# A change to a kernel

A Trainium2 kernel in Tile for eight cores. Each change is traced through the code before it is run; then its result is given, and at the end why.

## The inputs

From the reference program:

~~~python
kernel_name = 'mk_xattn_ffn_d1_seqx_r4_1f0990'
~~~

The reference program's inputs, by name, type and shape, before any split over the cores:

~~~text
x: bfloat16 [16, 256, 512]
ctx_2048: bfloat16 [16, 256, 512]
L0_xattn_Wq: bfloat16 [512, 512]
L0_xattn_bq: bfloat16 [512]
L0_xattn_Wk: bfloat16 [512, 512]
L0_xattn_bk: bfloat16 [512]
L0_xattn_Wv: bfloat16 [512, 512]
L0_xattn_bv: bfloat16 [512]
L0_xattn_Wo: bfloat16 [512, 512]
L0_xattn_bo: bfloat16 [512]
L0_ffn_gate_weight: bfloat16 [8, 512]
L0_ffn_gate_up_weights: bfloat16 [8, 704, 512]
L0_ffn_down_weights: bfloat16 [8, 512, 352]
L0_ffn_shared_gate_up: bfloat16 [1408, 512]
L0_ffn_shared_down: bfloat16 [512, 704]
~~~

## The kernel

This version passes the check below.

~~~python
import concourse.bass as bass
import concourse.tile as tile
from concourse import mybir
from concourse.masks import make_identity
BF = mybir.dt.bfloat16
F32 = mybir.dt.float32
U32 = mybir.dt.uint32
ALU = mybir.AluOpType
ACTF = mybir.ActivationFunctionType
AX = mybir.AxisListType
R8 = ("core_a", "core_b", "hbm")
GROUPS = [list(range(8))]
NEG = -1.0e30
CAP = 128
NS = 8 * CAP
def input_shard_spec():
    return {
        "x": (R8, None, None),
        "ctx_2048": (R8, None, None),
        "L0_ffn_gate_up_weights": (R8, None, None),
        "L0_ffn_down_weights": (R8, None, None),
        "L0_ffn_shared_gate_up": (R8, None),
        "L0_ffn_shared_down": (R8, None),
    }
def kernel(tc, ins, outs):
    nc = tc.nc
    out = outs[0]
    D = 512
    x_d = ins["x"][:, :, :].rearrange("a s d -> (a s) d").rearrange("(t p) d -> p t d", p=128)
    c_d = ins["ctx_2048"][:, :, :].rearrange("a s d -> (a s) d").rearrange("(t p) d -> p t d", p=128)
    xs = [nc.dram_tensor("xs_scratch%d" % b, [NS, D], BF) for b in range(2)]
    ys = [nc.dram_tensor("ys_scratch%d" % b, [NS, D], BF) for b in range(2)]
    from contextlib import ExitStack
    with ExitStack() as es:
        const = es.enter_context(tc.sbuf_pool(name="const", bufs=1))
        wts = es.enter_context(tc.sbuf_pool(name="wts", bufs=1))
        sml = es.enter_context(tc.sbuf_pool(name="sml", bufs=2))
        psp = es.enter_context(tc.psum_pool(name="ps", bufs=2))
        work_cm = tc.sbuf_pool(name="work", bufs=2)
        work = work_cm.__enter__()
        early_cm = tc.sbuf_pool(name="early", bufs=1)
        early = early_cm.__enter__()
        big_cm = tc.psum_pool(name="psbig", bufs=1)
        bigp = big_cm.__enter__()
        ident = const.tile([128, 128], BF, name="ident")
        make_identity(nc, ident[:])
        ctx_sb = wts.tile([128, 4, D], BF, name="ctx_sb", tag="cx")
        x_sb = wts.tile([128, 4, D], BF, name="x_sb", tag="xx")
        wn = {n: early.tile([128, 4, D], BF, name="wn_" + n, tag="wn", bufs=3) for n in "kqvo"}
        dn_w = early.tile([128, 4, D], BF, name="dn_n", tag="wn", bufs=3)
        dn_n = dn_w[:].rearrange("p a b -> p (a b)")[:, 0:4 * 352].rearrange("p (c f) -> p c f", c=4)
        wsrc = {n: ins["L0_xattn_W" + n][:, :].rearrange("(c p) d -> p c d", p=128) for n in "kvqo"}
        gu_n = wts.tile([128, 6, D], BF, name="gu_n", tag="gs")
        sgu_n = early.tile([128, 2, D], BF, name="sgu_n")
        sd_n = early.tile([64, 704], BF, name="sd_n")
        gw_n = early.tile([8, D], BF, name="gw_n")
        brow = early.tile([128, 3, D], BF, name="brow")
        bo_bc = early.tile([128, D], BF, name="bo_bc")
        nc.vector.memset(brow[:], 0.0)
        sgu_src = ins["L0_ffn_shared_gate_up"]
        gu_src = ins["L0_ffn_gate_up_weights"]
        nc.sync.dma_start(out=ctx_sb[:, 0:2], in_=c_d[:, 0:2])
        nc.scalar.dma_start(out=wn["k"][:], in_=wsrc["k"])
        nc.sync.dma_start(out=x_sb[:, 0:2], in_=x_d[:, 0:2])
        nc.scalar.dma_start(out=ctx_sb[:, 2:4], in_=c_d[:, 2:4])
        nc.sync.dma_start(out=wn["q"][:], in_=wsrc["q"])
        nc.sync.dma_start(out=brow[0:1, :, :].rearrange("o i d -> o (i d)")[:, 0:512], in_=ins["L0_xattn_bk"][:].rearrange("(o d) -> o d", o=1))
        nc.sync.dma_start(out=brow[0:1, 2, :], in_=ins["L0_xattn_bq"][:].rearrange("(o d) -> o d", o=1))
        nc.sync.dma_start(out=x_sb[:, 2:4], in_=x_d[:, 2:4])
        nc.sync.dma_start(out=wn["v"][:], in_=wsrc["v"])
        nc.sync.dma_start(out=brow[0:1, 1, :], in_=ins["L0_xattn_bv"][:].rearrange("(o d) -> o d", o=1))
        nc.sync.dma_start(out=sgu_n[:, 0, :], in_=sgu_src[0:128, :])
        nc.sync.dma_start(out=sgu_n[0:48, 1, :], in_=sgu_src[128:176, :])
        nc.sync.dma_start(out=gu_n[:, 0:5, :], in_=gu_src[0, 0:640, :].rearrange("(c p) d -> p c d", p=128))
        nc.sync.dma_start(out=gu_n[0:64, 5, :], in_=gu_src[0, 640:704, :])
        nc.sync.dma_start(out=bo_bc[:], in_=ins["L0_xattn_bo"][:].rearrange("(o d) -> o d", o=1).to_broadcast([128, D]))
        nc.sync.dma_start(out=sd_n[:], in_=ins["L0_ffn_shared_down"][:, :])
        nc.sync.dma_start(out=gw_n[:], in_=ins["L0_ffn_gate_weight"][:, :])
        nc.sync.dma_start(out=wn["o"][:], in_=wsrc["o"])
        nc.sync.dma_start(out=dn_n, in_=ins["L0_ffn_down_weights"][0, :, :].rearrange("(c p) f -> p c f", p=128))
        ones = const.tile([128, 128], BF, name="ones")
        nc.vector.memset(ones[:], 1.0)
        mhalf = const.tile([128, 2], F32, name="mhalf")
        nc.vector.memset(mhalf[:], -0.5)
        sel = const.tile([128, 4, 2, 16], BF, name="sel")
        nc.vector.memset(sel[:], 0.0)
        nc.gpsimd.affine_select(out=sel[:], in_=sel[:], pattern=[[0, 4], [-1, 2], [0, 16]],
                                compare_op=ALU.not_equal, fill=1.0, base=0, channel_multiplier=1)
        mneg = const.tile([128, 8, 2, 16], BF, name="mneg")
        nc.vector.memset(mneg[:], NEG)
        nc.gpsimd.affine_select(out=mneg[:], in_=mneg[:], pattern=[[0, 8], [-1, 2], [0, 16]],
                                compare_op=ALU.not_equal, fill=0.0, base=0, channel_multiplier=1)
        zrow = early.tile([128, D], BF, name="zrow")
        nc.vector.memset(zrow[:], 0.0)
        econst = const.tile([128, 2, 8], F32, name="econst")
        nc.vector.memset(econst[:], 2.718281828459045)
        upper = const.tile([128, 128], BF, name="upper")
        iota8 = const.tile([128, 8], F32, name="iota8")
        ebase = const.tile([128, 8], F32, name="ebase")
        def late_consts():
            nc.gpsimd.affine_select(out=upper[:], in_=ones[:], pattern=[[1, 128]],
                                    compare_op=ALU.is_gt, fill=0.0, base=0, channel_multiplier=-1)
            nc.gpsimd.iota(iota8[:], pattern=[[1, 8]], base=0, channel_multiplier=0, allow_small_or_imprecise_dtypes=True)
            nc.gpsimd.iota(ebase[:], pattern=[[CAP, 8]], base=0, channel_multiplier=0, allow_small_or_imprecise_dtypes=True)
        flip = [0]
        def evac(o, i):
            flip[0] ^= 1
            if flip[0]:
                nc.vector.tensor_copy(o, i)
            else:
                nc.scalar.copy(o, i)
        def ln_stats(src, nm):
            st = sml.tile([128, 2, 6], F32, name="st" + nm)
            mv = sml.tile([128, 2, 2], F32, name="mv" + nm)
            rs = sml.tile([128, 2], F32, name="rs" + nm)
            for t in range(2):
                nc.vector.bn_stats(st[:, t], src[:, t])
            for t in range(2):
                nc.vector.bn_aggr(mv[:, t], st[:, t])
            nc.vector.tensor_scalar(out=rs[:], in0=mv[:, :, 1], scalar1=1e-5, scalar2=None, op0=ALU.add)
            nc.gpsimd.tensor_tensor(out=rs[:], in0=rs[:], in1=mhalf[:], op=ALU.pow)
            return mv, rs
        def ln_norm(dst, src, mr):
            mv, rs = mr
            for t in range(2):
                nc.vector.tensor_scalar(out=dst[:, t], in0=src[:, t], scalar1=mv[:, t, 0:1], scalar2=rs[:, t:t + 1],
                                        op0=ALU.subtract, op1=ALU.mult)
        def tok_T(src, dst, b):
            tp = psp.tile([128, 4, 2, 128], BF, name="tp", tag="tp")
            for t in range(2):
                for c in range(4):
                    nc.tensor.transpose(tp[:, c, t, :], src[:, t, c * 128:(c + 1) * 128], ident[:])
            return tp
        def w_T(src, dst):
            for c2 in range(2):
                tp = psp.tile([128, 2, 4, 128], BF, name="tp", tag="tp")
                for c in range(2):
                    for r in range(4):
                        nc.tensor.transpose(tp[:, c, r, :], src[:, r, (c2 * 2 + c) * 128:(c2 * 2 + c + 1) * 128], ident[:])
                (nc.vector.tensor_copy if c2 else nc.scalar.copy)(dst[:, c2 * 2:c2 * 2 + 2, :], tp[:].rearrange("p c r k -> p c (r k)"))
        ctxT = early.tile([128, 4, D], BF, name="ctxT")
        ctxV = {}
        wT = {n: early.tile([128, 4, D], BF, name="wT_" + n, tag="wT", bufs=3) for n in "kqvo"}
        xnT = early.tile([128, 4, D], BF, name="xnT")
        KT = early.tile([128, 4, D], BF, name="KT")
        QT = early.tile([128, 4, D], BF, name="QT")
        V2 = early.tile([128, 4, D], BF, name="V2")
        x1 = wts.tile([128, 4, D], F32, name="x1")
        xn = early.tile([128, 4, D], BF, name="xn")
        def project(n, lhs, bias_idx):
            p = psp.tile([128, D], F32, name="mm", tag="mm")
            for c in range(4):
                nc.tensor.matmul(p[:], lhsT=lhs(c), rhs=wT[n][:, c, :], start=(c == 0), stop=(c == 3 and bias_idx is None))
            if bias_idx is not None:
                nc.tensor.matmul(p[:], lhsT=ones[:], rhs=brow[:, bias_idx, :], start=False, stop=True)
            return p
        def do_K(t):
            p = project("k", lambda c: ctxT[:, c, t * 128:(t + 1) * 128], 0)
            s = work.tile([128, D], BF, name="k_sb", tag="pj", bufs=3)
            nc.scalar.copy(s[:], p[:])
            nc.vector.transpose(KT[:, t, :].rearrange("p (q h) -> p h q", h=16), s[:])
        def do_Q(t):
            p = project("q", lambda c: xnT[:, c, t * 128:(t + 1) * 128], 2)
            s = work.tile([128, D], BF, name="q_sb", tag="pj", bufs=3)
            nc.scalar.copy(s[:], p[:])
            nc.vector.transpose(QT[:, t, :].rearrange("p (q h) -> p h q", h=16), s[:])
        def do_V(t):
            p = project("v", lambda c: ctxV[t // 2][:, c, (t % 2) * 128:(t % 2 + 1) * 128], 1)
            s = work.tile([128, D], BF, name="v_sb", tag="pj", bufs=3)
            nc.scalar.copy(s[:], p[:])
            vt = work.tile([128, D], BF, name="vt", tag="pj", bufs=3)
            nc.vector.transpose(vt[:], s[:])
            nc.vector.transpose(V2[:, t, :], vt[:].rearrange("p (g b s) -> p b s g", g=16, s=2))
        def ctx_T(b):
            tp = tok_T(ctx_sb[:, 2 * b:2 * b + 2], None, b)
            nc.vector.tensor_copy(ctxT[:, :, b * 256:(b + 1) * 256], tp[:].rearrange("p c t k -> p c (t k)"))
            ctxV[b] = early.tile([128, 4, 256], BF, name="ctxV", tag="ctxV", bufs=2)
            for t in range(2):
                nc.scalar.copy(ctxV[b][:, :, t * 128:(t + 1) * 128].rearrange("p c (g j e) -> p c g j e", j=4, g=4),
                               tp[:, :, t, :].rearrange("p c (j g e) -> p c g j e", j=4, g=4))
        def xn_T(b):
            tp = tok_T(xn[:, 2 * b:2 * b + 2], None, b)
            nc.scalar.copy(xnT[:, :, b * 256:(b + 1) * 256], tp[:].rearrange("p c t k -> p c (t k)"))
        S = bigp.tile([128, 4, 2, 256], F32, name="big", tag="big", bufs=1)
        touch = ([], [])
        def on_S(b, ins_, pe):
            for o, ope in touch[1 - b]:
                if not (pe and ope):
                    tc.declare_no_dep(ins_.ins, o.ins, reason="the batches use different halves of the banks")
            touch[b].append((ins_, pe))
        def scores(b):
            for j in range(4):
                m = nc.tensor.matmul(S[:, j, b, :], lhsT=sel[:].rearrange("p c s h -> p (c s h)"),
                                 rhs=mneg[:].rearrange("p b s g -> p (b s g)"), start=True, stop=False, skip_group_check=True)
                on_S(b, m, True)
            for tt in range(2):
                t = b * 2 + tt
                for i in range(4):
                    for c in range(4):
                        for j in range(4):
                            o = (8 * c + 2 * i) * 16
                            m = nc.tensor.matmul(S[32 * c:32 * c + 32, j, b, tt * 128 + i * 32: tt * 128 + i * 32 + 32],
                                             lhsT=QT[32 * j:32 * j + 32, t, o:o + 32], rhs=KT[32 * j:32 * j + 32, t, o:o + 32],
                                             start=False, stop=True, skip_group_check=True,
                                             tile_position=(32 * j, 32 * c))
                            on_S(b, m, True)
        def softmax_a(b):
            Sv = S[:, :, b, :].rearrange("p j (b k) -> p j b k", k=32)
            mx = sml.tile([128, 4, 8], F32, name="mx")
            on_S(b, nc.vector.tensor_reduce(out=mx[:], in_=Sv, axis=AX.X, op=ALU.max), False)
            m = nc.vector.tensor_tensor(out=Sv, in0=Sv, in1=mx[:].unsqueeze(3).to_broadcast([128, 4, 8, 32]), op=ALU.subtract)
            on_S(b, m, False)
            ex = work.tile([128, 4, 8, 32], BF, name="ex", bufs=2)
            on_S(b, nc.scalar.activation(ex[:], Sv, ACTF.Exp), False)
            return ex
        def softmax_b(ex):
            sm = sml.tile([128, 4, 8], F32, name="sm")
            nc.vector.tensor_reduce(out=sm[:], in_=ex[:], axis=AX.X, op=ALU.add)
            nc.vector.reciprocal(sm[:], sm[:])
            nc.vector.tensor_tensor(out=ex[:], in0=ex[:], in1=sm[:].unsqueeze(3).to_broadcast([128, 4, 8, 32]), op=ALU.mult)
        def softmax_c(ex):
            wt_ = work.tile([128, 4, 8, 32], BF, name="wgtT", bufs=1)
            nc.vector.transpose(wt_[:].rearrange("p j b k -> p (j b k)"), ex[:].rearrange("p j b k -> p (j b k)"))
            return wt_
        def av(b, wt_):
            for tt in range(2):
                t = b * 2 + tt
                v2 = V2[:, t, :].rearrange("p (b d) -> p b d", d=32)
                for i in range(4):
                    for j in range(4):
                        for c in range(4):
                            ov = S[32 * j:32 * j + 32, c, b, tt * 128:(tt + 1) * 128].rearrange("p (h e) -> p e h", h=16)
                            m = nc.tensor.matmul(ov[:, 2 * i:2 * i + 2, :],
                                             lhsT=v2[32 * c:32 * c + 32, j * 4 + i, :],
                                             rhs=wt_[32 * c:32 * c + 32, j, tt * 4 + i, :],
                                             start=True, stop=True, skip_group_check=True,
                                             tile_position=(32 * c, 32 * j))
                            on_S(b, m, True)
            osb = work.tile([128, 2, 16, 4, 8], BF, name="osb", bufs=1)
            at = work.tile([128, 2, D], BF, name="at", bufs=1)
            for tt in range(2):
                m = nc.scalar.copy(osb[:, tt].rearrange("p h c e -> p c h e"),
                                   S[:, :, b, tt * 128:(tt + 1) * 128].rearrange("p c (h e) -> p c h e", h=16))
                on_S(b, m, False)
                nc.vector.transpose(at[:, tt], osb[:, tt].rearrange("p h c e -> p (h c e)"))
            return at
        def at_T(b, at):
            tp = psp.tile([128, 4, 2, 128], BF, name="tp", tag="tp")
            for t in range(2):
                for c in range(4):
                    nc.tensor.transpose(tp[:, c, t, :], at[:, t, c * 128:(c + 1) * 128], ident[:])
            atT = work.tile([128, 4, 2, 128], BF, name="atT", bufs=1)
            nc.scalar.copy(atT[:], tp[:])
            return atT
        def o_proj(b, atT):
            for t in range(2):
                p = project("o", lambda c: atT[:, c, t, :], None)
                nc.vector.tensor_tensor(out=x1[:, 2 * b + t, :], in0=p[:], in1=x1[:, 2 * b + t, :], op=ALU.add)
            return ln_stats(x1[:, 2 * b:2 * b + 2, :], "b")
        def o_norm(b, mr):
            ln_norm(h2[:, 2 * b:2 * b + 2, :], x1[:, 2 * b:2 * b + 2, :], mr)
        def h2_T(b):
            tp = psp.tile([128, 4, 2, 128], BF, name="tp", tag="tp")
            for t in range(2):
                for c in range(4):
                    nc.tensor.transpose(tp[:, c, t, :], h2[:, 2 * b + t, c * 128:(c + 1) * 128], ident[:])
            nc.scalar.copy(h2T[:, :, b * 256:(b + 1) * 256], tp[:].rearrange("p c t k -> p c (t k)"))
        guT = early.tile([128, 4, 704], BF, name="guT")
        dnT = early.tile([128, 3, D], BF, name="dnT")
        sguT = early.tile([128, 4, 176], BF, name="sguT")
        sdT = early.tile([128, 6, 64], BF, name="sdT")
        nc.vector.memset(dnT[0:32, 2, :], 0.0)
        nc.vector.memset(sdT[0:64, 5, :], 0.0)
        gwT = wts.tile([128, 4, 8], BF, name="gwT")
        a_gu = wts.tile([128, 8, 4 * 704], BF, name="a_gu")
        a_dn = wts.tile([128, 8, 3 * D], BF, name="a_dn")
        a_sgu = wts.tile([128, 4, 1408], BF, name="a_sgu")
        a_sd = wts.tile([128, 8, 6 * 64], BF, name="a_sd")
        def sgu_T():
            tp = psp.tile([128, 4, 176], BF, name="tp", tag="tp")
            for c in range(4):
                nc.tensor.transpose(tp[:, c, 0:128], sgu_n[:, 0, c * 128:(c + 1) * 128], ident[:])
                nc.tensor.transpose(tp[:, c, 128:176], sgu_n[0:48, 1, c * 128:(c + 1) * 128], ident[0:48, 0:48])
            evac(sguT[:], tp[:])
        def gu_T():
            for c in range(4):
                tp = psp.tile([128, 704], BF, name="tp", tag="tp")
                for r in range(6):
                    pr = 128 if r < 5 else 64
                    nc.tensor.transpose(tp[:, r * 128:r * 128 + pr], gu_n[0:pr, r, c * 128:(c + 1) * 128], ident[0:pr, 0:pr])
                nc.scalar.copy(guT[:, c, :], tp[:])
        def dn_T():
            tp = psp.tile([128, 6, 64], BF, name="tp", tag="tp")
            for f in range(6):
                f0 = f * 128 if f < 5 else 576
                nc.tensor.transpose(tp[:, f, :], sd_n[:, f0:f0 + 128], ident[0:64, 0:64])
            nc.scalar.copy(sdT[:, 0:5, :], tp[:, 0:5, :])
            nc.scalar.copy(sdT[64:128, 5, :], tp[64:128, 5, :])
            for f, f0 in enumerate((0, 128, 224)):
                tp = psp.tile([128, 4, 128], BF, name="tp", tag="tp")
                for c in range(4):
                    nc.tensor.transpose(tp[:, c, :], dn_n[:, c, f0:f0 + 128], ident[:])
                tpv = tp[:].rearrange("p c k -> p (c k)")
                if f < 2:
                    nc.scalar.copy(dnT[:, f, :], tpv)
                else:
                    nc.scalar.copy(dnT[32:64, f, :], tpv[32:64])
                    nc.scalar.copy(dnT[64:128, f, :], tpv[64:128])
            tp = psp.tile([128, 4, 8], BF, name="tp", tag="tp")
            for c in range(4):
                nc.tensor.transpose(tp[:, c, :], gw_n[:, c * 128:(c + 1) * 128], ident[0:8, 0:8])
            nc.scalar.copy(gwT[:], tp[:])
        Mall = wts.tile([128, 4, 8], BF, name="Mall")
        idx_s = wts.tile([128, 8], U32, name="idx_s")
        idx_g = wts.tile([128, 8], U32, name="idx_g")
        wgt2 = wts.tile([128, 4, 2], F32, name="wgt2")
        lgs = wts.tile([128, 4, 8], F32, name="lgs")
        m8s = wts.tile([128, 4, 8], F32, name="m8s")
        okm = wts.tile([128, 4, 2], F32, name="okm")
        ohall = wts.tile([128, 4, 2, 8], F32, name="ohall")
        wraw = wts.tile([128, 4, 2], F32, name="wraw")
        nmax = wts.tile([1, 2], U32, name="nmax")
        scat = [[], []]
        SYNC = mybir.DependencyInfo(mybir.DependencyClass.Sync, mybir.DependencyReason.DATA)
        def gating(b):
            ts_ = (2 * b, 2 * b + 1)
            lp = psp.tile([128, 2, 8], F32, name="mm", tag="mm")
            for k, t in enumerate(ts_):
                for c in range(4):
                    nc.tensor.matmul(lp[:, k, :], lhsT=h2T[:, c, t * 128:(t + 1) * 128], rhs=gwT[:, c, :], start=(c == 0), stop=(c == 3))
            lg = lgs[:, 2 * b:2 * b + 2, :]
            nc.vector.tensor_copy(lg, lp[:])
            ix = sml.tile([128, 2, 8], U32, name="ix")
            for k, t in enumerate(ts_):
                nc.vector.max(m8s[:, t, :], lgs[:, t, :])
            for k, t in enumerate(ts_):
                nc.vector.max_index(ix[:, k, :], m8s[:, t, :], lgs[:, t, :])
            ixf = sml.tile([128, 2, 2], F32, name="ixf")
            nc.vector.tensor_copy(ixf[:], ix[:, :, 0:2])
            oh = ohall[:, 2 * b:2 * b + 2]
            nc.vector.tensor_tensor(out=oh, in0=iota8[:].unsqueeze(1).unsqueeze(1).to_broadcast([128, 2, 2, 8]),
                                    in1=ixf[:].unsqueeze(3).to_broadcast([128, 2, 2, 8]), op=ALU.is_equal)
            nc.vector.tensor_tensor(out=Mall[:, 2 * b:2 * b + 2, :], in0=oh[:, :, 0, :], in1=oh[:, :, 1, :], op=ALU.add)
            return ixf
        def gating2(b, ixf):
            ts_ = (2 * b, 2 * b + 1)
            oh = ohall[:, 2 * b:2 * b + 2]
            rp = psp.tile([128, 3, 8], F32, name="mm", tag="mm")
            nc.tensor.matmul(rp[:, 0, :], lhsT=upper[:], rhs=Mall[:, 2 * b, :], start=True, stop=True)
            nc.tensor.matmul(rp[:, 1, :], lhsT=ones[:], rhs=Mall[:, 2 * b, :], start=True, stop=False)
            nc.tensor.matmul(rp[:, 1, :], lhsT=upper[:], rhs=Mall[:, 2 * b + 1, :], start=False, stop=True)
            nc.tensor.matmul(rp[:, 2, :], lhsT=ones[:], rhs=Mall[:, 2 * b, :], start=True, stop=False)
            nc.tensor.matmul(rp[:, 2, :], lhsT=ones[:], rhs=Mall[:, 2 * b + 1, :], start=False, stop=True)
            rk = sml.tile([128, 2, 8], F32, name="rk")
            nc.vector.tensor_tensor(out=rk[:], in0=rp[:, 0:2], in1=ebase[:].unsqueeze(1).to_broadcast([128, 2, 8]), op=ALU.add)
            cnt = sml.tile([1, 8], F32, name="cnt")
            nc.scalar.copy(cnt[:], rp[0:1, 2, :])
            pr = sml.tile([128, 2, 2, 8], F32, name="pr")
            nc.vector.tensor_tensor(out=pr[:], in0=oh, in1=rk[:].unsqueeze(2).to_broadcast([128, 2, 2, 8]), op=ALU.mult)
            sl = sml.tile([128, 2, 2], F32, name="sl")
            nc.vector.tensor_reduce(out=sl[:], in_=pr[:], axis=AX.X, op=ALU.add)
            r_ = sml.tile([128, 2, 2], F32, name="r_")
            nc.vector.scalar_tensor_tensor(out=r_[:], in0=ixf[:], scalar=-float(CAP), in1=sl[:], op0=ALU.mult, op1=ALU.add)
            ok = okm[:, 2 * b:2 * b + 2, :]
            nc.vector.tensor_scalar(out=ok, in0=r_[:], scalar1=float(CAP), scalar2=None, op0=ALU.is_lt)
            nc.vector.tensor_tensor(out=idx_g[:, 4 * b:4 * b + 4].rearrange("p (k a) -> p k a", a=2), in0=sl[:], in1=ok, op=ALU.mult)
            ov = sml.tile([128, 2, 2], F32, name="ov")
            nc.vector.tensor_scalar(out=ov[:], in0=r_[:], scalar1=float(CAP), scalar2=100000.0, op0=ALU.is_ge, op1=ALU.mult)
            nc.vector.tensor_tensor(out=idx_s[:, 4 * b:4 * b + 4].rearrange("p (k a) -> p k a", a=2), in0=sl[:], in1=ov[:], op=ALU.add)
            for k, t in enumerate(ts_):
                for a in range(2):
                    col = 2 * t + a
                    sc = nc.gpsimd.indirect_dma_start(out=xs[b][:, :], out_offset=bass.IndirectOffsetOnAxis(ap=idx_s[:, col:col + 1], axis=0),
                                                      in_=h2[:, t, :], in_offset=None, bounds_check=NS - 1, oob_is_err=False)
                    tc.add_manual_dep(sc.ins, zf[b].ins.name, SYNC, reason="zero rows first")
                    for p_ in scat[b]:
                        tc.declare_no_dep(sc.ins, p_.ins, reason="slots are distinct rows")
                    scat[b].append(sc)
            nm = sml.tile([1, 1], F32, name="nm")
            nc.vector.tensor_reduce(out=nm[:], in_=cnt[:], axis=AX.X, op=ALU.max)
            nc.vector.tensor_copy(nmax[:, b:b + 1], nm[:])
        def gate_w(b):
            ts2 = slice(2 * b, 2 * b + 2)
            ee = sml.tile([128, 2, 8], F32, name="ee")
            es_ = sml.tile([128, 2], F32, name="es")
            nc.vector.tensor_tensor(out=ee[:], in0=m8s[:, ts2], in1=m8s[:, ts2, 0:1].to_broadcast([128, 2, 8]), op=ALU.subtract)
            nc.gpsimd.tensor_tensor(out=ee[:], in0=econst[:], in1=ee[:], op=ALU.pow)
            nc.vector.tensor_reduce(out=es_[:], in_=ee[:], axis=AX.X, op=ALU.add)
            nc.vector.reciprocal(es_[:], es_[:])
            nc.vector.tensor_tensor(out=wraw[:, ts2], in0=ee[:, :, 0:2], in1=es_[:].unsqueeze(2).to_broadcast([128, 2, 2]), op=ALU.mult)
            nc.vector.tensor_tensor(out=wgt2[:, ts2], in0=wraw[:, ts2], in1=okm[:, ts2], op=ALU.mult)
        sch = (0, 128, 256, 384, 512, 576)
        def shared_gu(b, i0=0, i1=6):
            for i, f0 in enumerate(sch):
                if not i0 <= i < i1:
                    continue
                p = psp.tile([128, 2, 256], F32, name="mm", tag="mm")
                for k in range(2):
                    for c in range(4):
                        nc.tensor.matmul(p[:, k, :], lhsT=a_sgu[:, c, 704 * k + f0:704 * k + f0 + 128],
                                         rhs=h2T[:, c, b * 256:(b + 1) * 256], start=(c == 0), stop=(c == 3))
                sg = sml.tile([128, 256], BF, name="sg", tag="sg", bufs=3)
                nc.scalar.activation(sg[:], p[:, 0, :], ACTF.Silu)
                nc.vector.tensor_tensor(out=sact[:, i, b * 256:(b + 1) * 256], in0=p[:, 1, :], in1=sg[:], op=ALU.mult)
        EV = mybir.EngineType
        with tc.manual_schedule(engines={EV.DVE, EV.Activation, EV.PE, EV.Pool, EV.SP}), \
                tc.collective(replica_groups=GROUPS, shared_outs=[a_sgu[:], a_gu[:], a_sd[:], a_dn[:]], sems=4) as cc:
            ctx_T(0)
            w_T(wn["k"], wT["k"])
            mr = ln_stats(x_sb[:, 0:2], "a")
            ctx_T(1)
            late_consts()
            do_K(0)
            ln_norm(xn[:, 0:2], x_sb[:, 0:2], mr)
            do_K(1)
            w_T(wn["q"], wT["q"])
            xn_T(0)
            mr = ln_stats(x_sb[:, 2:4], "a")
            do_K(2)
            do_K(3)
            ln_norm(xn[:, 2:4], x_sb[:, 2:4], mr)
            do_Q(0)
            do_Q(1)
            w_T(wn["v"], wT["v"])
            scores(0)
            xn_T(1)
            sgu_T()
            i0 = cc.remote_dma_broadcast_einops(a_sgu[:], sguT[:], remote_sem=cc.sems[0], repeat="R p c f -> S p c (R f)")
            ex0 = softmax_a(0)
            do_Q(2)
            do_Q(3)
            gu_T()
            i1 = cc.remote_dma_broadcast_einops(a_gu[:], guT[:].rearrange("p c f -> p (c f)"), remote_sem=cc.sems[1], repeat="R p f -> S p R f")
            softmax_b(ex0)
            wt0 = softmax_c(ex0)
            do_V(0)
            do_V(1)
            scores(1)
            ex1 = softmax_a(1)
            do_V(2)
            do_V(3)
            dn_T()
            for t in range(4):
                nc.gpsimd.tensor_tensor(out=x1[:, t, :], in0=x_sb[:, t, :], in1=bo_bc[:], op=ALU.add)
            i2 = cc.remote_dma_broadcast_einops(a_dn[:], dnT[:].rearrange("p c f -> p (c f)"), remote_sem=cc.sems[2], repeat="R p f -> S p R f")
            i3 = cc.remote_dma_broadcast_einops(a_sd[:], sdT[:].rearrange("p c f -> p (c f)"), remote_sem=cc.sems[3], repeat="R p f -> S p R f")
            cc.wait_inc(cc.sems[0], i0, acquire=[a_sgu[:]])
            cc.wait_inc(cc.sems[1], i1, acquire=[a_gu[:]])
            cc.wait_inc(cc.sems[2], i2, acquire=[a_dn[:]])
            cc.wait_inc(cc.sems[3], i3, acquire=[a_sd[:]])
            at0 = av(0, wt0)
            w_T(wn["o"], wT["o"])
            h2 = wts.tile([128, 4, D], BF, name="h2", tag="xx")
            h2T = wts.tile([128, 4, D], BF, name="h2T", tag="cx")
            sact = wts.tile([128, 6, D], BF, name="sact", tag="gs")
            zf = []
            for b in range(2):
                zf.append(nc.sync.dma_start(out=xs[b][:, :].rearrange("(n p) d -> p n d", p=128), in_=zrow[:].unsqueeze(1).to_broadcast([128, NS // 128, D])))
            softmax_b(ex1)
            atT0 = at_T(0, at0)
            mr0 = o_proj(0, atT0)
            wt1 = softmax_c(ex1)
            o_norm(0, mr0)
            h2_T(0)
            at1 = av(1, wt1)
            ixf0 = gating(0)
            shared_gu(0, 0, 1)
            atT1 = at_T(1, at1)
            gating2(0, ixf0)
            shared_gu(0, 1, 2)
            mr1 = o_proj(1, atT1)
            shared_gu(0, 2, 4)
            o_norm(1, mr1)
            shared_gu(0, 4, 6)
            h2_T(1)
            ixf1 = gating(1)
            shared_gu(1, 0, 1)
            gating2(1, ixf1)
            shared_gu(1, 1, 6)
            gate_w(0)
            gate_w(1)
        big_cm.__exit__(None, None, None)
        early_cm.__exit__(None, None, None)
        work_cm.__exit__(None, None, None)
        late = es.enter_context(tc.tile_pool(name="late", bufs=1, reuse_waits="tile"))
        psf = es.enter_context(tc.tile_pool(name="psffn", bufs=2, space=bass.MemoryType.PSUM, reuse_waits="tile"))
        actR = late.tile([128, 3, NS], BF, name="actR")
        def load_xg(b):
            xg = late.tile([128, 8, D], BF, name="xg", tag="xg", bufs=1)
            for g in range(2):
                ld = nc.sync.dma_start(out=xg[:, 4 * g:4 * g + 4, :], in_=xs[b][g * 512:(g + 1) * 512, :].rearrange("(n p) d -> p n d", p=128))
                for p_ in scat[b]:
                    tc.add_manual_dep(ld.ins, p_.ins.name, SYNC, reason="all rows are in place")
            return xg
        def xg_T(xg, xgT, pair):
            tp = psp.tile([128, 4, 2, 128], BF, name="tp", tag="tp")
            for k in range(2):
                for c in range(4):
                    nc.tensor.transpose(tp[:, c, k, :], xg[:, 2 * pair + k, c * 128:(c + 1) * 128], ident[:])
            evac(xgT[:, :, pair * 256:(pair + 1) * 256], tp[:].rearrange("p c t k -> p c (t k)"))
        def routed_gu(pair, xgT):
            for i, f0 in enumerate((0, 128, 224)):
                p = psf.tile([128, 2, 2, 128], F32, name="gu", tag="gu")
                for k in range(2):
                    for q in range(2):
                        e = 2 * pair + q
                        for c in range(4):
                            nc.tensor.matmul(p[:, k, q, :], lhsT=a_gu[:, e, c * 704 + 352 * k + f0:c * 704 + 352 * k + f0 + 128],
                                             rhs=xgT[:, c, e * CAP:(e + 1) * CAP], start=(c == 0), stop=(c == 3))
                sg = sml.tile([128, 256], BF, name="sg", tag="sg", bufs=3)
                nc.scalar.activation(sg[:], p[:, 0].rearrange("p q n -> p (q n)"), ACTF.Silu)
                nc.vector.tensor_tensor(out=actR[:, i, pair * 256:(pair + 1) * 256], in0=p[:, 1].rearrange("p q n -> p (q n)"), in1=sg[:], op=ALU.mult)
        def routed_down(b, pair):
            yt = late.tile([128, 2, D], BF, name="yt", tag="yt", bufs=3)
            for q in range(2):
                e = 2 * pair + q
                pd = psf.tile([128, D], F32, name="pd", tag="pd")
                for i in range(3):
                    nc.tensor.matmul(pd[:], lhsT=actR[:, i, e * CAP:(e + 1) * CAP], rhs=a_dn[:, e, i * D:(i + 1) * D],
                                     start=(i == 0), stop=(i == 2))
                evac(yt[:, q, :], pd[:])
            nc.sync.dma_start(out=ys[b][pair * 256:(pair + 1) * 256, :].rearrange("(m p) d -> p m d", p=128), in_=yt[:])
        def routed(b, xg):
            xgT = late.tile([128, 4, NS], BF, name="xgT", tag="xgT", bufs=1)
            xg_T(xg, xgT, 0)
            xg_T(xg, xgT, 1)
            for pr_ in range(4):
                routed_gu(pr_, xgT)
                if pr_ < 2:
                    xg_T(xg, xgT, pr_ + 2)
                if pr_:
                    routed_down(b, pr_ - 1)
            routed_down(b, 3)
        def gathers(b):
            gt = [late.tile([128, D], BF, name="gt%d" % k, tag="gt%d" % k, bufs=1) for k in range(4)]
            for k in range(4):
                nc.gpsimd.indirect_dma_start(out=gt[k][:], out_offset=None, in_=ys[b][:, :],
                                             in_offset=bass.IndirectOffsetOnAxis(ap=idx_g[:, 4 * b + k:4 * b + k + 1], axis=0),
                                             bounds_check=NS - 1, oob_is_err=False)
            return gt
        ob = [late.tile([128, D], BF, name="ob%d" % t) for t in range(4)]
        every = [late.tile([128, 8, D], BF, name="every%d" % t, tag="every%d" % t) for t in range(4)]
        o_d = out[:, :, :].rearrange("a s d -> (a s) d").rearrange("(r t p) d -> p r t d", r=8, p=128)
        def shared_down(b, gt):
            for k in range(2):
                t = 2 * b + k
                pd = psf.tile([128, D], F32, name="pd", tag="pd")
                for i in range(6):
                    nc.tensor.matmul(pd[:], lhsT=sact[:, i, t * 128:(t + 1) * 128], rhs=a_sd[:, :, i * 64:(i + 1) * 64], start=(i == 0), stop=(i == 5))
                nc.vector.tensor_tensor(out=x1[:, t, :], in0=pd[:], in1=x1[:, t, :], op=ALU.add)
        def combine(b, gt):
            for k in range(2):
                t = 2 * b + k
                nc.vector.scalar_tensor_tensor(out=x1[:, t, :], in0=gt[2 * k][:], scalar=wgt2[:, t, 0:1], in1=x1[:, t, :], op0=ALU.mult, op1=ALU.add)
                nc.vector.scalar_tensor_tensor(out=ob[t][:], in0=gt[2 * k + 1][:], scalar=wgt2[:, t, 1:2], in1=x1[:, t, :], op0=ALU.mult, op1=ALU.add)
        xg0 = load_xg(0)
        routed(0, xg0)
        shared_down(0, None)
        gt0 = gathers(0)
        xg1 = load_xg(1)
        with tc.collective(replica_groups=GROUPS, shared_outs=[e[:] for e in every], sems=4) as cc:
            def send(t):
                inc = cc.remote_dma_broadcast_einops(every[t][:], ob[t][:], remote_sem=cc.sems[t], repeat="R p f -> S p R f")
                cc.wait_inc(cc.sems[t], inc, acquire=[every[t][:]])
                nc.sync.dma_start(out=o_d[:, :, t, :], in_=every[t][:])
            combine(0, gt0)
            send(0)
            send(1)
            routed(1, xg1)
            shared_down(1, None)
            gt1 = gathers(1)
            combine(1, gt1)
            send(2)
            send(3)
~~~

## The check

Each version is built for the chip and then run in the instruction-level simulator with its race detector on. The run must end, and the outputs must be finite and agree with the reference within bounds. A version can fail by a data race, a semaphore race, a deadlock, NaN or inf, wrong values, a read of memory that it has not written, or a refusal by the build. The simulator fills memory that was never written with NaN and refuses most reads of bytes that still belong to an earlier tile. Tile gives a tile its slot at its first write; tiles of one tag take their slots in the order in which the code first writes them, while other ready work may be reordered; a deadlock over slots is found when the kernel is built.

## Change 1, to the kernel above

~~~diff
--- before.py
+++ after.py
@@ -62,13 +62,12 @@
         nc.sync.dma_start(out=ctx_sb[:, 0:2], in_=c_d[:, 0:2])
         nc.scalar.dma_start(out=wn["k"][:], in_=wsrc["k"])
         nc.sync.dma_start(out=x_sb[:, 0:2], in_=x_d[:, 0:2])
-        nc.scalar.dma_start(out=ctx_sb[:, 2:4], in_=c_d[:, 2:4])
-        nc.sync.dma_start(out=wn["q"][:], in_=wsrc["q"])
-        nc.sync.dma_start(out=brow[0:1, :, :].rearrange("o i d -> o (i d)")[:, 0:512], in_=ins["L0_xattn_bk"][:].rearrange("(o d) -> o d", o=1))
-        nc.sync.dma_start(out=brow[0:1, 2, :], in_=ins["L0_xattn_bq"][:].rearrange("(o d) -> o d", o=1))
+        nc.scalar.dma_start(out=wn["q"][:], in_=wsrc["q"])
+        for i, n in enumerate("kvq"):
+            nc.sync.dma_start(out=brow[0:1, i, :], in_=ins["L0_xattn_b" + n][:].rearrange("(o d) -> o d", o=1))
+        nc.sync.dma_start(out=wn["v"][:], in_=wsrc["v"])
+        nc.sync.dma_start(out=ctx_sb[:, 2:4], in_=c_d[:, 2:4])
         nc.sync.dma_start(out=x_sb[:, 2:4], in_=x_d[:, 2:4])
-        nc.sync.dma_start(out=wn["v"][:], in_=wsrc["v"])
-        nc.sync.dma_start(out=brow[0:1, 1, :], in_=ins["L0_xattn_bv"][:].rearrange("(o d) -> o d", o=1))
         nc.sync.dma_start(out=sgu_n[:, 0, :], in_=sgu_src[0:128, :])
         nc.sync.dma_start(out=sgu_n[0:48, 1, :], in_=sgu_src[128:176, :])
         nc.sync.dma_start(out=gu_n[:, 0:5, :], in_=gu_src[0, 0:640, :].rearrange("(c p) d -> p c d", p=128))
@@ -131,13 +130,13 @@
                 for c in range(4):
                     nc.tensor.transpose(tp[:, c, t, :], src[:, t, c * 128:(c + 1) * 128], ident[:])
             return tp
-        def w_T(src, dst):
+        def w_T(src, dst, act=False):
             for c2 in range(2):
                 tp = psp.tile([128, 2, 4, 128], BF, name="tp", tag="tp")
                 for c in range(2):
                     for r in range(4):
                         nc.tensor.transpose(tp[:, c, r, :], src[:, r, (c2 * 2 + c) * 128:(c2 * 2 + c + 1) * 128], ident[:])
-                (nc.vector.tensor_copy if c2 else nc.scalar.copy)(dst[:, c2 * 2:c2 * 2 + 2, :], tp[:].rearrange("p c r k -> p c (r k)"))
+                (nc.vector.tensor_copy if c2 and not act else nc.scalar.copy)(dst[:, c2 * 2:c2 * 2 + 2, :], tp[:].rearrange("p c r k -> p c (r k)"))
         ctxT = early.tile([128, 4, D], BF, name="ctxT")
         ctxV = {}
         wT = {n: early.tile([128, 4, D], BF, name="wT_" + n, tag="wT", bufs=3) for n in "kqvo"}
@@ -165,9 +164,13 @@
             nc.scalar.copy(s[:], p[:])
             nc.vector.transpose(QT[:, t, :].rearrange("p (q h) -> p h q", h=16), s[:])
         def do_V(t):
+            return do_V2(t, do_V1(t))
+        def do_V1(t):
             p = project("v", lambda c: ctxV[t // 2][:, c, (t % 2) * 128:(t % 2 + 1) * 128], 1)
-            s = work.tile([128, D], BF, name="v_sb", tag="pj", bufs=3)
+            s = work.tile([128, D], BF, name="v_sb", tag="vsb", bufs=2)
             nc.scalar.copy(s[:], p[:])
+            return s
+        def do_V2(t, s):
             vt = work.tile([128, D], BF, name="vt", tag="pj", bufs=3)
             nc.vector.transpose(vt[:], s[:])
             nc.vector.transpose(V2[:, t, :], vt[:].rearrange("p (g b s) -> p b s g", g=16, s=2))
@@ -408,77 +411,79 @@
             ctx_T(0)
             w_T(wn["k"], wT["k"])
             mr = ln_stats(x_sb[:, 0:2], "a")
-            ctx_T(1)
-            late_consts()
             do_K(0)
             ln_norm(xn[:, 0:2], x_sb[:, 0:2], mr)
             do_K(1)
             w_T(wn["q"], wT["q"])
             xn_T(0)
-            mr = ln_stats(x_sb[:, 2:4], "a")
-            do_K(2)
-            do_K(3)
-            ln_norm(xn[:, 2:4], x_sb[:, 2:4], mr)
+            late_consts()
             do_Q(0)
             do_Q(1)
             w_T(wn["v"], wT["v"])
+            mr = ln_stats(x_sb[:, 2:4], "a")
             scores(0)
+            sv0 = do_V1(0)
+            ex0 = softmax_a(0)
+            sv1 = do_V1(1)
+            ln_norm(xn[:, 2:4], x_sb[:, 2:4], mr)
+            do_V2(0, sv0)
+            ctx_T(1)
             xn_T(1)
+            softmax_b(ex0)
+            wt0 = softmax_c(ex0)
             sgu_T()
             i0 = cc.remote_dma_broadcast_einops(a_sgu[:], sguT[:], remote_sem=cc.sems[0], repeat="R p c f -> S p c (R f)")
-            ex0 = softmax_a(0)
+            do_V2(1, sv1)
+            do_K(2)
+            do_K(3)
+            gu_T()
+            i1 = cc.remote_dma_broadcast_einops(a_gu[:], guT[:].rearrange("p c f -> p (c f)"), remote_sem=cc.sems[1], repeat="R p f -> S p R f")
             do_Q(2)
             do_Q(3)
-            gu_T()
-            i1 = cc.remote_dma_broadcast_einops(a_gu[:], guT[:].rearrange("p c f -> p (c f)"), remote_sem=cc.sems[1], repeat="R p f -> S p R f")
-            softmax_b(ex0)
-            wt0 = softmax_c(ex0)
-            do_V(0)
-            do_V(1)
+            at0 = av(0, wt0)
+            w_T(wn["o"], wT["o"], act=True)
             scores(1)
-            ex1 = softmax_a(1)
-            do_V(2)
-            do_V(3)
-            dn_T()
+            atT0 = at_T(0, at0)
+            sv2 = do_V1(2)
             for t in range(4):
                 nc.gpsimd.tensor_tensor(out=x1[:, t, :], in0=x_sb[:, t, :], in1=bo_bc[:], op=ALU.add)
+            ex1 = softmax_a(1)
+            mr0 = o_proj(0, atT0)
+            sv3 = do_V1(3)
+            dn_T()
             i2 = cc.remote_dma_broadcast_einops(a_dn[:], dnT[:].rearrange("p c f -> p (c f)"), remote_sem=cc.sems[2], repeat="R p f -> S p R f")
             i3 = cc.remote_dma_broadcast_einops(a_sd[:], sdT[:].rearrange("p c f -> p (c f)"), remote_sem=cc.sems[3], repeat="R p f -> S p R f")
             cc.wait_inc(cc.sems[0], i0, acquire=[a_sgu[:]])
             cc.wait_inc(cc.sems[1], i1, acquire=[a_gu[:]])
             cc.wait_inc(cc.sems[2], i2, acquire=[a_dn[:]])
             cc.wait_inc(cc.sems[3], i3, acquire=[a_sd[:]])
-            at0 = av(0, wt0)
-            w_T(wn["o"], wT["o"])
             h2 = wts.tile([128, 4, D], BF, name="h2", tag="xx")
             h2T = wts.tile([128, 4, D], BF, name="h2T", tag="cx")
             sact = wts.tile([128, 6, D], BF, name="sact", tag="gs")
             zf = []
             for b in range(2):
                 zf.append(nc.sync.dma_start(out=xs[b][:, :].rearrange("(n p) d -> p n d", p=128), in_=zrow[:].unsqueeze(1).to_broadcast([128, NS // 128, D])))
-            softmax_b(ex1)
-            atT0 = at_T(0, at0)
-            mr0 = o_proj(0, atT0)
-            wt1 = softmax_c(ex1)
+            do_V2(2, sv2)
             o_norm(0, mr0)
             h2_T(0)
+            softmax_b(ex1)
+            do_V2(3, sv3)
+            ixf0 = gating(0)
+            wt1 = softmax_c(ex1)
+            gating2(0, ixf0)
             at1 = av(1, wt1)
-            ixf0 = gating(0)
-            shared_gu(0, 0, 1)
+            shared_gu(0, 0, 2)
             atT1 = at_T(1, at1)
-            gating2(0, ixf0)
-            shared_gu(0, 1, 2)
+            shared_gu(0, 2, 3)
             mr1 = o_proj(1, atT1)
-            shared_gu(0, 2, 4)
+            shared_gu(0, 3, 5)
             o_norm(1, mr1)
-            shared_gu(0, 4, 6)
+            shared_gu(0, 5, 6)
             h2_T(1)
             ixf1 = gating(1)
             shared_gu(1, 0, 1)
             gating2(1, ixf1)
             shared_gu(1, 1, 6)
-            gate_w(0)
-            gate_w(1)
         big_cm.__exit__(None, None, None)
         early_cm.__exit__(None, None, None)
         work_cm.__exit__(None, None, None)
@@ -563,6 +568,8 @@
                 inc = cc.remote_dma_broadcast_einops(every[t][:], ob[t][:], remote_sem=cc.sems[t], repeat="R p f -> S p R f")
                 cc.wait_inc(cc.sems[t], inc, acquire=[every[t][:]])
                 nc.sync.dma_start(out=o_d[:, :, t, :], in_=every[t][:])
+            gate_w(0)
+            gate_w(1)
             combine(0, gt0)
             send(0)
             send(1)
~~~

### Trace

1. Hunks in order.
 - Loads: `wn["q"]` moves to the scalar queue. A loop over "kvq" fills `brow` rows 0, 1, 2. `ctx_sb[:, 2:4]` moves to sync.
 - `w_T` gains `act`, which sends both evacuations to ScalarE.
 - `do_V` splits into `do_V1`/`do_V2`, and `v_sb` moves from tag "pj" to new tag "vsb", bufs=2.
 - The manual schedule is reordered: batch 1 of ctx, K, Q and V comes later, and `av(0)` and `w_T(wn["o"])` come before `scores(1)`.
 - `gate_w(0)` and `gate_w(1)` move into the second collective block, before `combine(0, gt0)`.

2. Biases. Enumerating "kvq" gives bk to row 0, bv to row 1, bq to row 2. `do_K` uses index 0, `do_V1` uses 1, `do_Q` uses 2. `nc.vector.memset(brow[:], 0.0)` still precedes and fills the other 127 partitions. The rows match.

3. Tag "wn", bufs=3. First writes run k, q, v, o, dn. The o load needs wn_k free after `w_T(wn["k"], ...)`; the dn load needs wn_q free after `w_T(wn["q"], ...)`. Could sync block on them while holding a load that those calls need? Every load for K, Q, `brow`, `ctx_sb`, `x_sb` and `wn["v"]` stands ahead of both on sync or on scalar. No cycle.

4. Tag "wT", bufs=3. wT_o takes the slot of wT_k, whose last reader is now `do_K(3)`. That call stands before `w_T(wn["o"], wT["o"], act=True)`, so the write waits only on earlier work.

5. Tag "vsb", two slots. sv0 and sv1 fill them. sv2's copy waits for the DVE transpose in `do_V2(0, sv0)`, and sv3's for `do_V2(1, sv1)`; both stand earlier than `do_V1(2)`. Tag "pj" is now written k0, k1, q0, q1, vt0, vt1, k2, k3, q2, q3, vt2, vt3. k2 reuses q1's slot, whose transpose is earlier. Each wait points backwards in program order, so these tags cannot deadlock.

6. Does the extra 2 KiB fit? Bytes per partition, rounded to 32:
 - const about 1,700;
 - wts 14,336 + 8,192 + 45,056 + 24,576 + 11,264 + 6,144 plus about 832 = 110,400;
 - sml about 3,648;
 - work 3,072 + 2,048 + 4,096 + 4×2,048 = 17,408;
 - early 73,728.
 The sum is about 206,900 against about 208 KiB, leaving about 6 KB. PSUM stays at 2 + 2 + 4 banks.

7. Producers before consumers.
 - `do_K(0)` and `do_K(1)` read `ctxT[:, :, 0:256]`, from `ctx_T(0)`.
 - `do_V1(0)` and `do_V1(1)` read ctxV[0] after `w_T(wn["v"], ...)`.
 - `do_K(2)` and `do_V1(2)` follow `ctx_T(1)`; `do_Q(2)` follows `xn_T(1)`, which follows the second `ln_norm`.
 - `av(0)` reads V2 rows 0 and 1 after `do_V2(1, sv1)`; `av(1)` follows `do_V2(3, sv3)` and `softmax_c(ex1)`.
 - `o_proj(0, atT0)` follows the Pool loop writing `x1` and follows wT_o.
 - `gating2(0, ixf0)` follows `late_consts()`.
 All these bytes are written first.

8. Single-slot tiles. wt1 is written after `av(0)` has read wt0. `at`, `osb` and `atT` for batch 1 follow `at_T(0, at0)` and `o_proj(0, atT0)`. h2 takes tag "xx" after the last `x_sb` read in the Pool loop; h2T takes "cx" after `ctx_T(1)`; `sact` takes "gs" after `gu_T()`.

9. S: the shape [128, 4, 2, 256] F32 puts one j in each 2 KiB bank, with b=0 and b=1 in its halves. Written bits: the Trainium skill's PSUM page says a `first_mm` matmul clears the bits over the whole bank in the quadrants it writes. `av(0)` uses start=True and now precedes `scores(1)`. Could it clear bits in the middle of the batch 1 sums? PE keeps program order, and `on_S` keeps PE to PE edges. The mneg matmul for batch 1 starts after `av(0)` and sets its bits again before the adding matmuls. `av` never accumulates, so a clear of its half by `scores(1)` costs nothing.

10. S across engines: `on_S` drops edges between batches unless both sides are PE.
 - `softmax_a(0)` against `scores(1)`: QT rows 2 and 3 pass through ACT and DVE after the Exp and the subtract, so these are ordered.
 - `softmax_a(1)` against the `osb` copies of batch 0: the DVE transposes into `at` wait for those copies and stand earlier on DVE, so these are ordered.
 - `osb` copies of batch 0 on ACT against `scores(1)` on PE: between them PE runs only 16 transposes of `w_T(wn["o"], ...)`. Their two "tp" slots were freed by the `gu_T` copies, which precede the `osb` copies on ACT. QT and KT rows 2 and 3 are also finished earlier. No printed edge makes `scores(1)` wait for `osb`.

11. What can that pair touch? ACT reads `S[:, :, 0, ...]`, PE writes `S[:, j, 1, :]`: disjoint bytes in the same four banks and all quadrants. On silicon, the PSUM page counts overlapping access to one bank and quadrant by two engines as a collision even at disjoint columns.
 Timing: two ACT copies of 512 elements take about (172+512)/1.2 ≈ 570 ns each, so about 1.1 µs. Sixteen 128-column transposes take about 0.9 µs warm and 1.7 µs cold. Overlap is possible, though short. Byte for byte there is no race. Whether the check counts the bank pair without overlapping bytes is not settled by the printed lines.

12. `gate_w` late. It reads `m8s`, `okm` and `econst`, in pools still open, and writes `wgt2` before `combine(0, gt0)` reads it. The Pool power op has only SBUF operands. `shared_gu(0, ...)` is cut 0-2, 2-3, 3-5, 5-6, covering all six chunks.

13. Collectives. i0 to i3 are still sent before the four `cc.wait_inc` calls, each on its own semaphore, and the sources are written before each send. Pool does the x1 additions before i2 and waits on nothing later.

14. Weighing: order, slots, space and values all close. The riskiest access is `scores(1)` beside the batch 0 `osb` copies. Bytewise it closes on the b index in `S[:, j, b, ...]`; by bank it stays open, so a reported bank conflict is the main alternative. The forecast is a pass, with that reservation.

Verdict before the run: it passes the check (chance of passing: 60 in 100).

### Result

The version failed with a data race.

~~~text
concourse.bass_interp.WorkerRaceCondition: Worker process crashed during simulation: 1 (exit code 1), 2 (exit code 1), 3 (exit code 1), 4 (exit code 1), 5 (exit code 1), 6 (exit code 1), 7 (exit code 1), 8 (exit code 1)
Worker 1 raised bass_rust.PsumBankConflict: PSUM bank conflict (core 0): PE WRITE(big_183) and the earlier Activation READ(big_183) both use PSUM bank 4, partitions 0-31, and nothing orders them: the earlier instruction is Activation instruction #28 and engine PE is only synchronized with Activation instructions through #24. Two engines may not access one 2048-byte PSUM bank within the same 32-partition quadrant at the same time, reads included and whether or not their bytes overlap (here partitions 0-127 on Activation and 0-127 on PE): the bank is one single-ported RAM per partition and the h [cut]
Prior Instruction I-754 : ACT TensorCopy out=[dt.bfloat16@osb_750_set+512:[[1024, 128], [8, 4], [32, 16], [1, 8]]] in=[dt.float32@big_183_set+128:[[2048, 128], [512, 4], [1, 128]]]  update:S[Activation_88]++1 layer=timed_kernel
Current Instruction I-776 :  PE Matmult out=[dt.float32@big_183_set+256:[[2048, 128], [1, 256]]] in=[dt.bfloat16@mneg_162_set:[[256, 128], [1, 256]], dt.bfloat16@sel_157_set:[[128, 128], [1, 128]]] start_tensor_calc=True stop_tensor_calc=False tile_size=(128, 128) tile_position=(0, 0) ldweights=False  layer=timed_kernel
Prior Instruction Traceback:
File "kernel.py", line 443, in kernel
at0 = av(0, wt0)
File "kernel.py", line 245, in av
m = nc.scalar.copy(osb[:, tt].rearrange("p h c e -> p c h e"),
~~~

## Trying a fix

Step 10 found this fault: I-754, Activation #28, is `av(0, wt0)`'s second `osb` copy; I-776 is the mneg matmul of `scores(1)`. PE is synchronized only through #24. The repair needs a path from both copies to PE; `at_T(0, at0)` already waits for their transposes.

~~~diff
--- before.py
+++ after.py
@@ -443,6 +443,6 @@
             at0 = av(0, wt0)
             w_T(wn["o"], wT["o"], act=True)
+            atT0 = at_T(0, at0)
             scores(1)
-            atT0 = at_T(0, at0)
             sv2 = do_V1(2)
             for t in range(4):
~~~

The PE transposes in `at_T` read both halves of `at`, which DVE writes after the two `osb` copies, so `scores(1)` behind them is ordered after Activation #28. No tile is added and the order of the "tp" writes is unchanged. The other pairs between batches in `on_S` stay ordered through `av(0)`, `scores(1)` or the transposes. A later fault could still be hidden in the moved `gate_w` calls or the collectives; that risk is modest. Chance of passing: 80 in 100.

The patched version passed the check.

The run confirms that `scores(1)` behind `at_T(0, at0)` passes the check; no chip ran it. This is a cure: both `osb` copies now precede the batch 1 writes. It adds slightly more order than the bank needs, since PE waits for the DVE transposes too, and gives up the overlap of `scores(1)` with them and with the copies. The waivers in `on_S` remain, so another reordering could expose a pair again.

## Why change 1 failed

The PSUM page of the Trainium skill makes bank and 32-partition quadrant the unit for two engines, and measured the collision even on disjoint columns: error 1004 and mostly wrong reads. `on_S` waives the edges by halves of a bank, which that rule does not allow unless something else orders the pair. A chip is exposed whenever the accesses overlap; that timing was not run.

Before the change, `scores(1)` stood ahead of `av(0, wt0)`, and `at_T(0, at0)`, which needs the copies, stood ahead of `av(1, wt1)`.

The trace in hindsight. Step 11 cited the bank rule after step 10 had found no edge, yet it left open whether the check counts a bank pair without overlapping bytes, and step 14 forecast a pass. The printed list of the check does not name a bank conflict, but the PSUM page makes the unit bank and quadrant, not bytes, so the unordered pair gave no ground for forecasting a pass. The time estimate settles nothing either, since an unordered pair is the fault itself.

Step 10's first bullet gives a wrong reason. The `mneg` matmul reads `sel` and `mneg`, not QT, so QT rows 2 and 3 do not hold it. What orders it after the Exp is `av(0, wt0)`, which reads wt0 and stands earlier on PE; in the patched version `at_T(0, at0)` stands between them.

To carry over. When a kernel waives dependencies between halves of a PSUM bank and its schedule is reordered, find for each cross-engine pair another wait that orders it. For a matmul, count only what its own operands or instructions ahead of it on PE wait for, not the operands of the matmuls behind it. Disjoint columns do not close the pair.
